# A change to a kernel

A Trainium2 kernel in raw Bass. Each change is traced through the code before it is run; then its result is given, and at the end why.

## The inputs

From the reference program:

~~~python
kernel_name = 'mk_perceiver_d1_seqx_r8_22f2fb'
~~~

The reference program's inputs, by name, type and shape:

~~~text
x: float32 [4, 128, 128]
ctx_1024: float32 [4, 2048, 128]
mask_Bx1xSxS2_if1: int32 [4, 1, 128, 2048]
L0_xattn_Wq: float32 [128, 128]
L0_xattn_bq: float32 [128]
L0_xattn_Wk: float32 [128, 128]
L0_xattn_bk: float32 [128]
L0_xattn_Wv: float32 [128, 128]
L0_xattn_bv: float32 [128]
L0_xattn_Wo: float32 [128, 128]
L0_xattn_bo: float32 [128]
L0_attn_wq: float32 [128, 128]
L0_attn_bq: float32 [128]
L0_attn_wk: float32 [128, 128]
L0_attn_bk: float32 [128]
L0_attn_wv: float32 [128, 128]
L0_attn_bv: float32 [128]
L0_ffn_W_exp: float32 [128, 512]
L0_ffn_b_exp: float32 [512]
L0_ffn_up_weights: float32 [9, 256, 2, 2]
L0_ffn_up_bias: float32 [512]
L0_ffn_down_weights: float32 [9, 256, 2, 2]
L0_ffn_W_con: float32 [512, 128]
L0_ffn_b_con: float32 [128]
L0_ffn_down_bias: float32 [128]
~~~

## The kernel

This version passes the check below. Parts that the changes do not touch are left out, as marked.

~~~python
from contextlib import ExitStack
import concourse.bass as bass
from concourse import mybir
F32 = mybir.dt.float32
BF16 = mybir.dt.bfloat16
I32 = mybir.dt.int32
ALU = mybir.AluOpType
ACT = mybir.ActivationFunctionType
# ... lines 9 to 19 stand in the diff
    KEYS = ctxT_in.shape[2]
    H, DK = 16, 8
    KT = KEYS // 128
    PAIRS = H // 2
    QUADS = H // 4
    G = B * QUADS
    CHUNKS = KEYS // 512
    WAVES = G * CHUNKS
    HID = w_exp.shape[1]
    HB = HID // 128
    STAGES = w_up.shape[0]
    VT = 3
    assert S == 128 and D == 128 and CHUNKS == 4 and HB == 4
    with ExitStack() as es:
        def sb(name, shape, dt=F32):
            return es.enter_context(nc.sbuf_tensor(name, shape, dt))
        def psum(name, shape):
            return es.enter_context(nc.psum_tensor(name, shape, F32))
        def sem(name):
            return es.enter_context(nc.semaphore(name))
# ... lines 40 to 50 left out
        ident = sb("ident", [128, 128])
# ... lines 52 to 59 left out
        ctxT = sb("ctxT", [128, 2, KEYS])
        kparts = sb("kparts", [128, 3, KEYS], BF16)
        krest = sb("krest", [128, 2, 512])
        kstack = sb("kstack", [128, 2, PAIRS, KEYS], BF16)
        qstack = sb("qstack", [128, PAIRS, B * S], BF16)
# ... lines 65 to 112 left out
        mask_sb = kstack[:, 0, :, :].rearrange("p a k -> p (a k)").bitcast(I32).rearrange("p (b k) -> p b k", b=B)
        g_mem = kstack[:].rearrange("p a b k -> p (a b k)").bitcast(F32)
        g_kT, g_keep, g_drop, g_s, g_pT, g_v, g_mask = (g_mem[:, KEYS * i:KEYS * i + KEYS] for i in range(7))
        g_q, g_qh, g_heads, g_negmax, g_sum = (g_mem[:, a:b] for a, b in (
# ... lines 117 to 121 left out
        in_x, in_x1, in_wq, in_wk, in_wv, in_rows, in_tail = map(sem, ("in_x", "in_x1", "in_wq", "in_wk", "in_wv", "in_rows", "in_tail"))
        in_ctx = [[sem(f"in_ctx{i}{c}") for c in range(CHUNKS)] for i in range(2)]
        in_block, in_ffn, in_row, row_out = sem("in_block"), sem("in_ffn"), sem("in_row"), sem("row_out")
        in_stage = [sem("in_stage0"), sem("in_stage1")]
        q_out = [sem("q_out0"), sem("q_out1")]
        q_in = [sem("q_in0"), sem("q_in1")]
        q_in_first = sem("q_in_first")
        k_out = [sem(f"k_out{c}") for c in range(CHUNKS)]
# ... lines 130 to 136 stand in the diff
        act = sem("act_chain")
        stage_done = sem("stage_done")
        consts = sem("consts")
        var_ready, rstd_ready, xn_ready, xnT_ps, xnT_ready, q_ps, qf_ready, q_split = map(
            sem, ("var_ready", "rstd_ready", "xn_ready", "xnT_ps", "xnT_ready", "q_ps", "qf_ready", "q_split"))
        k_ps, k1_ready, krest_ready, k2_ready, k3_ready, v_ps, v_ready, vt_ones = map(
            sem, ("k_ps", "k1_ready", "krest_ready", "k2_ready", "k3_ready", "v_ps", "v_ready", "vt_ones"))
        a_ps, a_max, pv_done = map(sem, ("a_ps", "a_max", "pv_done"))
        b_ps = [sem("b_ps0"), sem("b_ps1")]
        p_ready = [sem("p_ready0"), sem("p_ready1")]
        negmax_ready, mparts_ready, m_ps, m_ready = map(sem, ("negmax_ready", "mparts_ready", "m_ps", "m_ready"))
        oT_ready, o_ps, osum_ready, att_ready = map(sem, ("oT_ready", "o_ps", "osum_ready", "att_ready"))
        tail_ps, tail_sb, t_var, t_rs, x1v_ready, xo_ready, t_xn_ready, s_max_ready = map(
            sem, ("tail_ps", "tail_sb", "t_var", "t_rs", "x1v_ready", "xo_ready", "t_xn_ready", "s_max_ready"))
        up_b_ready, down_ready, out_bias_ready, up_ps, gelu_ready, dn_tps, w_dn_ready, dn_ps, y_ready = map(
            sem, ("up_b_ready", "down_ready", "out_bias_ready", "up_ps", "gelu_ready", "dn_tps", "w_dn_ready", "dn_ps", "y_ready"))
        mask_in = sem("mask_in")
        mask_read, low_ready, low_ps, low_read, flag_ready = map(
            sem, ("mask_read", "low_ready", "low_ps", "low_read", "flag_ready"))
        q_saved, g_in_q, g_in_mask, g_mask_read, g_k_ready, g_qh_ready, g_s_ps, g_max_ready, g_p_ready = map(
            sem, ("q_saved", "g_in_q", "g_in_mask", "g_mask_read", "g_k_ready", "g_qh_ready", "g_s_ps", "g_max_ready", "g_p_ready"))
        g_pT_ps, g_pT_ready, g_o_ps, g_o_read, g_dve = map(
            sem, ("g_pT_ps", "g_pT_ready", "g_o_ps", "g_o_read", "g_dve"))
        def chain_of(eng, s):
            n = [0]
            def link(ins, wait=True):
                n[0] += 1
                ins.then_inc(s, 1)
                if wait:
                    eng.wait_ge(s, n[0])
            return link
# ... lines 168 to 179 left out
        def shared_task(n, place):
            b, at = divmod(n, CHUNKS * QUADS)
# ... lines 182 to 217 left out
        bank_of, before, last = {}, {}, {}
        free_at = [0, 0, 0, 0]
        def give(task, bank, at):
# ... lines 221 to 224 left out
            free_at[bank] = at + turns(task)
# ... lines 226 to 230 left out
        at = 0
        for n in range(WAVES):
            for e in range(2):
                for task in (("key", n, e, 1), ("key", n, e, 0), shared_task(n, e)):
                    if task:
                        give(task, min(range(4), key=lambda i: free_at[i]), at)
                        at += 1
        for task in [("out", G - 1, "out", 0)] + [("tail", B - 1, what, 0) for what in TAIL]:
            give(task, 2, at)
        G_PREP = [("k", c) for c in range(CHUNKS)] + [("v", c) for c in range(CHUNKS)]
        general = [t for b in range(B, 2 * B) for t in [("prep", b) + p for p in G_PREP] + [("tail", b, what, 0) for what in TAIL]]
        before[general[0]] = (y_ready, B)
# ... lines 243 to 249 stand in the diff
        WARM, FILL, KEEP = 24, 28, 12
        UP_BANK = (ps_c[:, 0, :], ps_c[:, 1, :], ps_c[:, 2, :], ps_a[:, 3, :])
        DOWN_BANK = (ps_a[:, 0, :], ps_a[:, 1, :], ps_o[:], ps_m)
# ... lines 253 to 255 left out
        PIECES = [("blocks", 0)] + [("stage", n) for n in range(STAGES)] + [("row", 0)] + [("stage", n) for n in range(STAGES, 2 * STAGES)]
# ... lines 257 to 261 left out
        pieces_of[-1] = pieces_of[-1] + PIECES[at_piece:]
        def masked(eng):
# ... lines 264 to 284 stand in the diff
            part = Q_PART[s0]
            eng.wait_ge(q_split, 3 * i + part + 1)
            eng.dma_start(q_scratch[DK * s0:DK * (s0 + n), :, sl].rearrange("(s d) h c -> (d h) s c", s=n),
                          qparts[:, part:part + 1, sl].broadcast_to([128, n, S * (b1 - b0)])).then_inc(q_out[i], 16)
        def get_q(eng, i, heads, p0, p1, done):
            b0, b1 = PHASES[i]
            sl = slice(S * b0, S * b1)
            eng.wait_ge(zeros_ready[i], 1)
# ... lines 293 to 299 stand in the diff
                if b >= 2:
                    sp.wait_ge(v_ps, CHUNKS * (b - 2) + c + 1)
                    sp.wait_ge(k_ps, CHUNKS * (b - 2) + c + 1)
                sl = slice(512 * c, 512 * c + 512)
                sp.dma_start(ctxT[:, b % 2, sl], ctxT_in[b % B, :, sl]).then_inc(in_ctx[b % 2][c], 16)
            sp.dma_start(x_sb[:, 0, :], x[0]).then_inc(in_x, 16)
            load_ctx(0, 0)
            sp.dma_start(x_sb[:, 1:B, :], x[1:B].rearrange("b s d -> s b d")).then_inc(in_x1, 16)
            sp.dma_start(wq_sb[:], w_q).then_inc(in_wq, 16)
# ... lines 309 to 347 stand in the diff
                load_ctx(2, c)
            sp.dma_start(rows[:].rearrange("p r d -> p (r d)"), bias_rows.partition_broadcast(128)).then_inc(in_rows, 16)
# ... lines 350 to 375 stand in the diff
                for z in range(QUADS):
# ... lines 377 to 384 stand in the diff
                sp.dma_start(mask_sb[:, m, :], mask[m, 0]).then_inc(mask_in, 16)
            def store(turn):
                for b in range(B):
                    sp.wait_ge(y_ready, B * turn + b + 1)
                    sp.dma_start(out[b], y_sb[:, b, :]).then_inc(y_out, 16)
# ... lines 390 to 396 stand in the diff
                    if b >= 1:
                        sp.wait_ge(g_mask_read, b)
# ... lines 399 to 403 left out
        def _(gp):
            link = chain_of(gp, pool)
            link(nc.gpsimd.memset(ident[:], 0.0))
            link(nc.gpsimd.affine_select(out=ident[:], in_=ident[:], compare_op=ALU.not_equal, fill=1.0, base=0,
                                         pattern=[[-1, 128]], channel_multiplier=1))
# ... lines 409 to 415 stand in the diff
                sl = slice(512 * c, 512 * c + 512)
                nc.gpsimd.tensor_copy(kparts[:, 1, sl], krest[:, c % 2, :]).then_inc(k2_ready, 1)
            def split_third(b, c):
                n = CHUNKS * b + c
                gp.wait_ge(k2_ready, n + 1)
                sl = slice(512 * c, 512 * c + 512)
                nc.gpsimd.tensor_tensor(kparts[:, 0, sl], krest[:, c % 2, :], kparts[:, 1, sl],
                                        ALU.subtract).then_inc(k3_ready, 1)
            def split_max(g):
# ... lines 425 to 428 left out
                part = mparts[:, i, :, :].rearrange("q e (h c) -> q e h c", h=2)
                if g == 0:
                    gp.wait_ge(consts, 3)
                link(nc.gpsimd.tensor_copy(part[:, :, :, MAX_ROW], negmax[:, i, :, :]))
                link(nc.gpsimd.tensor_tensor(mrest[:, i, :, :], negmax[:, i, :, :], part[:, :, :, MAX_ROW], ALU.subtract))
                link(nc.gpsimd.tensor_copy(part[:, :, :, MAX_ROW + 1], mrest[:, i, :, :]))
                nc.gpsimd.tensor_tensor(part[:, :, :, MAX_ROW + 2], mrest[:, i, :, :], part[:, :, :, MAX_ROW + 1],
# ... lines 436 to 439 left out
            def add_value_bias(b):
                gp.wait_ge(in_rows, 16)
                nc.gpsimd.tensor_tensor(x1v[:], x1[:], rows[:, 1, :], ALU.add).then_inc(x1v_ready, 1)
            def load_stage(n):
                src = w_up[n] if n < STAGES else w_down[2 * STAGES - 1 - n]
                gp.dma_start(stage_w[:, n % 2, :], src.partition_broadcast(128)).then_inc(in_stage[n % 2], 16)
            def butterfly(s, by_row, y, turn, weights, done=None):
                weights = weights.rearrange("p (n s i j) -> p n i j s", s=s, i=2, j=2)
                parts, _, size = y.shape
                yr = y[:, turn % 2, :].rearrange("p (n i s) -> p n i s", i=2, s=s)
                shape = [parts, size // (2 * s), 2, s]
                first, second = (yr[:, :, e:e + 1, :].broadcast_to(shape) for e in range(2))
# ... lines 452 to 454 left out
                link(nc.gpsimd.tensor_tensor(va, w0, first, ALU.mult), wait=False)
                link(nc.gpsimd.tensor_tensor(vb, w1, second, ALU.mult))
                added = nc.gpsimd.tensor_tensor(y[:, (turn + 1) % 2, :], a, b, ALU.add)
                if done is None:
                    link(added)
                else:
                    added.then_inc(done, 1)
                    if turn + 2 < 2 * STAGES:
                        load_stage(turn + 2)
            def piece(what, n):
# ... lines 465 to 471 left out
                elif what == "row":
# ... lines 473 to 477 left out
                    for i in range(HB):
                        link(nc.gpsimd.tensor_copy(up_bcol[BLOCK * i:BLOCK * i + BLOCK, :],
                                                   row_y[:, (STAGES - INNER) % 2, :].rearrange("c (j k) -> c k j", k=4)[:, i, :]))
                    nc.gpsimd.tensor_tensor(up_bcol[:], up_bcol[:], ub_col[:], ALU.add).then_inc(up_b_ready, 1)
# ... lines 482 to 494 left out
            def split_q(i):
                sl = slice(S * PHASES[i][0], S * PHASES[i][1])
                gp.wait_ge(qf_ready, i + 1)
                nc.gpsimd.tensor_copy(qparts[:, 0, sl], qf[:, sl]).then_inc(q_split, 1)
                gp.wait_ge(q_split, 3 * i + 1)
                link(nc.gpsimd.tensor_tensor(qrest[:, sl], qf[:, sl], qparts[:, 0, sl], ALU.subtract))
                nc.gpsimd.tensor_copy(qparts[:, 1, sl], qrest[:, sl]).then_inc(q_split, 1)
                gp.wait_ge(q_split, 3 * i + 2)
                nc.gpsimd.tensor_tensor(qparts[:, 2, sl], qrest[:, sl], qparts[:, 1, sl], ALU.subtract).then_inc(q_split, 1)
# ... lines 504 to 508 left out
                split_third(0, c)
            nc.gpsimd.memset(mparts[:], 0.0).then_inc(consts, 1)
# ... lines 511 to 517 stand in the diff
            for c in range(CHUNKS - 1):
                split_second(1, c)
                split_third(1, c)
            K_AT = {wave // CHUNKS: task for (wave, place), task in PREP_AT.items() if task[2] == "k"}
            for g in range(G):
                b, z = divmod(g, QUADS)
# ... lines 524 to 533 left out
                if g == 0:
                    load_stage(0)
                    load_stage(1)
                    for i in range(1, QUADS):
# ... lines 538 to 540 left out
                if g == 2:
# ... lines 542 to 544 left out
                    nc.gpsimd.tensor_tensor(xo_sb[:], x_sb[:], rows[:, 0:1, :].broadcast_to([128, B, D]), ALU.add).then_inc(xo_ready, 1)
                    nc.gpsimd.tensor_tensor(out_bias[:], rows[:, 2, :], rows[:, 3, :], ALU.add).then_inc(out_bias_ready, 1)
# ... lines 547 to 555 left out
        def _(act_e):
            link = chain_of(act_e, act)
            def take(task, src):
                kind, b, what, c = task
                n = CHUNKS * b + c
                sl = slice(512 * c, 512 * c + 512)
                if what == "max":
                    act_e.wait_ge(m_ps, b + 1)
                    g_b, z = divmod(b, QUADS)
                    for h in range(2):
                        at = 64 * h + MAX_ROW
                        nc.scalar.copy(qstack[at:at + MROWS, 2 * z:2 * z + 2, S * g_b:S * g_b + S],
                                       src[at:at + MROWS, 0:128].bitcast(BF16).rearrange("m (e s) -> m e s", e=2)).then_inc(m_ready, 1)
                elif what == "k" and b >= B:
                    act_e.wait_ge(k_ps, n + 1)
                    nc.scalar.activation(g_kT[:, sl], src, ACT.Identity, bias=cols[:, 1:2]).then_inc(g_k_ready, 1)
                elif what == "v" and b >= B:
                    act_e.wait_ge(v_ps, n + 1)
                    nc.scalar.copy(g_v[:, sl], src).then_inc(v_ready, 1)
                elif what == "k":
                    act_e.wait_ge(k_ps, n + 1)
# ... lines 577 to 583 stand in the diff
                    if b >= VT:
                        act_e.wait_ge(pv_done, CHUNKS * QUADS * (b - VT + 1))
                    nc.scalar.copy(vt[:, b % VT, 4 * c:4 * c + 4, :, 0:DK],
                                   src.rearrange("p (t h d) -> p t h d", t=4, h=H)).then_inc(v_ready, 1)
                elif kind == "tail":
                    if what in ("project", "self_out"):
                        return
                    act_e.wait_ge(tail_ps, len(TAIL) * b + TAIL.index(what) + 1)
                    if what == "turn_att":
                        nc.scalar.activation(attT[:], src[:, 0:S], ACT.Identity, bias=cols[:, 2:3]).then_inc(tail_sb, 1)
                    elif what == "turn_x1":
                        nc.scalar.copy(t_xnT[:], src[:, 0:S]).then_inc(tail_sb, 1)
                    elif what == "qkv":
                        link(nc.scalar.activation(s_qT[:], src[:, 0:S], ACT.Identity, bias=abq_s[:], scale=float(D) ** -0.5), wait=False)
                        link(nc.scalar.activation(s_kT[:], src[:, S:2 * S], ACT.Identity, bias=cols[:, 4:5]), wait=False)
                        nc.scalar.copy(s_v[:], src[:, 2 * S:2 * S + D]).then_inc(tail_sb, 1)
                    elif what == "scores":
                        act_e.wait_ge(s_max_ready, b + 1)
                        nc.scalar.activation(s_p[:], src[:, 0:S], ACT.Exp, bias=s_negmax[:],
                                             accum_out=s_sum[:]).then_inc(tail_sb, 1)
                    elif what == "turn_p":
                        nc.scalar.copy(s_pT[:], src[:, 0:S]).then_inc(tail_sb, 1)
                    elif what == "turn_x2":
                        nc.scalar.copy(f_xnT[:, S * (b % B):S * (b % B) + S], src[:, 0:S]).then_inc(tail_sb, 1)
            def exp_half(n, e, h):
                act_e.wait_ge(b_ps[h], 2 * n + e + 1)
                if n >= 2 and (e, h) == (0, 1):
                    act_e.wait_ge(pv_done, n - 1)
                nc.scalar.activation(probs[:, n % 2, e, h, :], ring(("key", n, e, h)), ACT.Exp).then_inc(p_ready[h], 1)
            def take_outputs(g):
                act_e.wait_ge(pv_done, CHUNKS * (g + 1))
                if g >= 2:
                    act_e.wait_ge(o_ps, g - 1)
                nc.scalar.copy(oT[:, g % 2, :], ps_o[:, 0:S]).then_inc(oT_ready, 1)
            def take_xn(i):
                b0, b1 = PHASES[i]
                act_e.wait_ge(xnT_ps, i + 1)
                nc.scalar.copy(xnT[:, S * b0:S * b1], ps_o[:, S * b0:S * b1]).then_inc(xnT_ready, 1)
            act_e.dma_start(wk_sb[:], w_k).then_inc(in_wk, 16)
            act_e.dma_start(cols[:], bias_cols).then_inc(in_wk, 16)
            act_e.wait_ge(consts, 2)
# ... lines 625 to 649 stand in the diff
            take(("prep", 1, "k", 0), K1_BANK)
            for n in range(WAVES):
                g, c = divmod(n, CHUNKS)
# ... lines 653 to 670 left out
            def hidden(turn, i, j0, j1):
                b0, b1 = FFN_PHASES[i]
                sl = slice(S * b0, S * b1)
                act_e.wait_ge(up_b_ready, 1)
                for j in range(j0, j1):
                    act_e.wait_ge(up_ps, HB * (2 * turn + i) + j + 1)
                    nc.scalar.activation(f_h[:, j, sl], UP_BANK[j][:, sl], ACT.Gelu,
# ... lines 678 to 691 left out
            with masked(act_e):
                act_e.wait_ge(y_out, 16 * B)
                for b in range(B):
                    for what, c in G_PREP:
                        take(("prep", B + b, what, c), ps_m)
                    with act_e.Fori(0, H) as h:
                        n = h + H * b + 1
                        act_e.wait_ge(g_max_ready, n)
                        nc.scalar.activation(g_s, g_s, ACT.Exp, bias=g_negmax, accum_out=g_sum).then_inc(g_p_ready, 1)
                        act_e.wait_ge(g_pT_ps, n)
# ... lines 702 to 708 left out
        def _(ve):
            link = chain_of(ve, dve)
            def split_rest(b, c, src):
                n = CHUNKS * b + c
                sl = slice(512 * c, 512 * c + 512)
                ve.wait_ge(k1_ready, n + 1)
                if n >= 2:
                    ve.wait_ge(k3_ready, n - 1)
                nc.vector.scalar_tensor_tensor(out=krest[:, c % 2, :], in0=src, scalar=cols[:, 1:2],
                                               in1=kparts[:, 2, sl], op0=ALU.add, op1=ALU.subtract).then_inc(krest_ready, 1)
            def split_second(c):
                ve.wait_ge(krest_ready, c + 1)
                nc.vector.tensor_copy(kparts[:, 1, 512 * c:512 * c + 512], krest[:, c % 2, :]).then_inc(k2_ready, 1)
            def wave_max(m, e):
                g, c = divmod(m, CHUNKS)
                for h in range(2):
                    n = 4 * m + 2 * e + h
                    ve.wait_ge(a_ps, n + 1)
                    nc.vector.tensor_reduce(smax[:, g % 2, e, h, c:c + 1], ps_c[:, n % 3, :], AX.X, ALU.max).then_inc(a_max, 1)
# ... lines 728 to 733 left out
            def take_sums(g):
                ve.wait_ge(o_ps, g + 1)
                b, z = divmod(g, QUADS)
                src = ring(("out", g, "out", 0))[:, 0:128].rearrange("q (j d) -> q j d", j=4)[:, :, 0:DK + 1]
                nc.vector.tensor_copy(osum[:, b % 2, 4 * z:4 * z + 4, :], src).then_inc(osum_ready, 1)
            def normalise(b):
                if b < B:
                    ve.wait_ge(osum_ready, QUADS * (b + 1))
# ... lines 742 to 748 left out
            def take(task, src):
# ... lines 750 to 760 left out
                if what == "project":
# ... lines 762 to 765 left out
                    nc.vector.tensor_tensor(x1[:], src[:, 0:D], xo_sb[:, b % B, :], ALU.add).then_inc(tail_sb, 1)
                    ve.wait_ge(tail_sb, len(TAIL) * b + TAIL.index(what) + 1)
                    tail_stats(x1[:])
                elif what == "scores":
                    nc.vector.tensor_reduce(s_negmax[:], src[:, 0:S], AX.X, ALU.max, negate=True).then_inc(s_max_ready, 1)
                elif what == "self_out":
                    nc.vector.scalar_tensor_tensor(out=x2[:, b % B, :], in0=src[:, 0:D], scalar=s_rsum[:], in1=x1v[:],
                                                   op0=ALU.mult, op1=ALU.add).then_inc(tail_sb, 1)
# ... lines 774 to 783 left out
            def search_mask(b):
                ve.wait_ge(mask_in, 16 * B)
                nc.vector.tensor_reduce(mask_min[:, b:b + 1], mask_sb[:, b, :], AX.X, ALU.min,
                                        apply_absolute_value=True).then_inc(mask_read, 1)
            def lowest_mask():
                ve.wait_ge(mask_read, B)
                nc.vector.tensor_reduce(mask_low[:], mask_min[:], AX.X, ALU.min).then_inc(low_ready, 1)
            def set_flag():
                ve.wait_ge(low_ps, 1)
                nc.vector.tensor_reduce(flag_f[:], ps_o[0:1, 0:128], AX.X, ALU.min).then_inc(low_read, 1)
                ve.wait_ge(low_read, 1)
                nc.vector.tensor_scalar(flag[:], flag_f[:], 0.0, None, ALU.is_equal).then_inc(flag_ready, 1)
            def take_q(i):
                sl = slice(S * PHASES[i][0], S * PHASES[i][1])
                ve.wait_ge(q_ps, i + 1)
                nc.vector.tensor_scalar(qf[:, sl], ps_m[:, sl], cols[:, 0:1], float(DK) ** -0.5, ALU.add, ALU.mult).then_inc(qf_ready, 1)
            def split_q(i):
                sl = slice(S * PHASES[i][0], S * PHASES[i][1])
                ve.wait_ge(qf_ready, i + 1)
                nc.vector.tensor_copy(qparts[:, 0, sl], qf[:, sl]).then_inc(q_split, 1)
                ve.wait_ge(q_split, 3 * i + 1)
                link(nc.vector.tensor_tensor(qrest[:, sl], qf[:, sl], qparts[:, 0, sl], ALU.subtract))
                nc.vector.tensor_copy(qparts[:, 1, sl], qrest[:, sl]).then_inc(q_split, 1)
                ve.wait_ge(q_split, 3 * i + 2)
                nc.vector.tensor_tensor(qparts[:, 2, sl], qrest[:, sl], qparts[:, 1, sl], ALU.subtract).then_inc(q_split, 1)
            def stats_x(i):
                b0, b1 = PHASES[i]
                ve.wait_ge((in_x, in_x1)[i], 16)
                for b in range(b0, b1):
                    link(nc.vector.bn_stats(stats[:, b, :], x_sb[:, b, :]), wait=(b == b1 - 1))
                for b in range(b0, b1):
                    link(nc.vector.bn_aggr(moments[:, b, :], stats[:, b, :]), wait=(b == b1 - 1))
                nc.vector.tensor_scalar_add(moments[:, b0:b1, 1], moments[:, b0:b1, 1], EPS).then_inc(var_ready, 1)
            def norm_x(i):
                b0, b1 = PHASES[i]
                ve.wait_ge(rstd_ready, i + 1)
                for b in range(b0, b1):
# ... lines 821 to 827 stand in the diff
            ve.wait_ge(in_wk, 32)
            split_rest(0, 0, K_BANK[0])
            split_second(0)
# ... lines 831 to 844 left out
            for n in range(WAVES):
                g, c = divmod(n, CHUNKS)
                b, z = divmod(g, QUADS)
# ... lines 848 to 853 left out
                if between and between[0] == "out":
                    take_sums(between[1])
                    if between[1] % QUADS == QUADS - 1:
                        normalise(between[1] // QUADS)
# ... lines 858 to 879 left out
            def add_bias(b0, b1):
                link(nc.vector.tensor_tensor(x2b[:, b0:b1, :], x2[:, b0:b1, :],
                                             out_bias[:].unsqueeze(1).broadcast_to([128, b1 - b0, D]), ALU.add))
            def result(turn, b):
                ve.wait_ge(dn_ps, B * turn + b + 1)
                nc.vector.tensor_tensor(y_sb[:, b, :], DOWN_BANK[b][:, 0:D], x2b[:, b, :], ALU.add).then_inc(y_ready, 1)
# ... lines 886 to 899 left out
                for b in range(B):
                    result(turn, b)
# ... lines 902 to 908 stand in the diff
                    nc.vector.tensor_scalar(g_drop, g_mask.bitcast(I32), 0.0, None, ALU.is_equal).then_inc(g_mask_read, 1)
                    ve.wait_ge(g_mask_read, b + 1)
                    link(nc.vector.tensor_scalar(g_keep, g_drop, -1.0, 1.0, ALU.mult, ALU.add))
                    LINKS = 2 * CHUNKS
                    with ve.Fori(0, H) as h:
                        n = h + H * b + 1
                        nc.vector.tensor_scalar(g_qh, g_q[:, S * b:S * b + S], g_heads[:, bass.ds(h, 1)], None,
                                                ALU.mult).then_inc(g_qh_ready, 1)
                        ve.wait_ge(g_s_ps, n)
                        for c in range(CHUNKS):
                            sl = slice(512 * c, 512 * c + 512)
                            nc.vector.tensor_tensor(g_s[:, sl], g_bank(c), g_keep[:, sl], ALU.mult).then_inc(g_dve, 1)
                            ve.wait_ge(g_dve, (n - 1) * LINKS + 2 * c + 1)
                            nc.vector.scalar_tensor_tensor(out=g_s[:, sl], in0=g_drop[:, sl], scalar=-1e9, in1=g_s[:, sl],
                                                           op0=ALU.mult, op1=ALU.add).then_inc(g_dve, 1)
                        ve.wait_ge(g_dve, n * LINKS)
                        nc.vector.tensor_reduce(g_negmax, g_s, AX.X, ALU.max, negate=True).then_inc(g_max_ready, 1)
                        ve.wait_ge(g_o_ps, n)
                        sums = osum[:, b % 2, :, :]
                        nc.vector.tensor_copy(sums[:, bass.ds(h, 1), 0:DK], ps_m[:, 0:DK].unsqueeze(1)).then_inc(g_o_read, 1)
                        nc.vector.tensor_copy(sums[:, bass.ds(h, 1), DK:DK + 1], g_sum.unsqueeze(1)).then_inc(g_o_read, 1)
                    ve.wait_ge(g_o_read, 2 * H * (b + 1))
# ... lines 931 to 935 left out
        def _(pe):
            def put(task, dst):
                kind, b, what, c = task
                n = CHUNKS * b + c
                if what == "out":
                    pe.wait_ge(oT_ready, b + 1)
                    nc.tensor.transpose(dst[:, 0:128], oT[:, b % 2, :], ident[:]).then_inc(o_ps, 1)
                elif what == "max":
                    pe.wait_ge(mparts_ready, b + 1)
                    for e in range(2):
                        ins = nc.tensor.transpose(dst[:, 64 * e:64 * e + 64].bitcast(BF16), mparts[:, b % 2, e, :], identb[:])
                    ins.then_inc(m_ps, 1)
                elif what == "down":
                    pe.wait_ge(stage_done, 2 * STAGES)
                    for j in range(HB):
                        ins = nc.tensor.transpose(dst[:, 128 * j:128 * j + 128], down_y[:, 0, 128 * j:128 * j + 128], ident[:])
                    ins.then_inc(dn_tps, 1)
                elif what == "k":
                    pe.wait_ge(in_ctx[b % 2][c], 16 * (b // 2 + 1))
                    pe.wait_ge(in_wk, 32)
                    nc.tensor.matmul(dst, wk_sb[:], ctxT[:, b % 2, 512 * c:512 * c + 512], start=True, stop=True).then_inc(k_ps, 1)
                elif what == "v":
                    pe.wait_ge(in_ctx[b % 2][c], 16 * (b // 2 + 1))
                    pe.wait_ge(in_wv, 16)
                    for t in range(4):
                        key = 512 * c + 128 * t
                        ins = nc.tensor.matmul(dst[:, 128 * t:128 * t + 128], ctxT[:, b % 2, key:key + 128], wv_sb[:],
                                               start=True, stop=True)
                    ins.then_inc(v_ps, 1)
                elif what == "turn_att":
                    pe.wait_ge(att_ready, b + 1)
                    nc.tensor.transpose(dst[:, 0:S], att[:], ident[:]).then_inc(tail_ps, 1)
                elif what == "project":
                    pe.wait_ge(in_tail, 64)
                    nc.tensor.matmul(dst[:, 0:D], attT[:], wo_sb[:], start=True, stop=True).then_inc(tail_ps, 1)
                elif what in ("turn_x1", "turn_x2"):
                    pe.wait_ge(t_xn_ready, 2 * b + 1 + (what == "turn_x2"))
                    nc.tensor.transpose(dst[:, 0:S], t_xn[:], ident[:]).then_inc(tail_ps, 1)
                elif what == "qkv":
                    nc.tensor.matmul(dst[:, 0:S], aq_sb[:], t_xnT[:], start=True, stop=True)
                    nc.tensor.matmul(dst[:, S:2 * S], ak_sb[:], t_xnT[:], start=True, stop=True)
                    nc.tensor.matmul(dst[:, 2 * S:2 * S + D], t_xnT[:], av_sb[:], start=True, stop=True).then_inc(tail_ps, 1)
                elif what == "scores":
                    nc.tensor.matmul(dst[:, 0:S], s_qT[:], s_kT[:], start=True, stop=True).then_inc(tail_ps, 1)
                elif what == "turn_p":
                    nc.tensor.transpose(dst[:, 0:S], s_p[:], ident[:]).then_inc(tail_ps, 1)
                elif what == "self_out":
                    nc.tensor.matmul(dst[:, 0:D], s_pT[:], s_v[:], start=True, stop=True).then_inc(tail_ps, 1)
            def put_shared(task, dst=ps_m):
# ... lines 985 to 987 left out
                put(task, dst)
            def by_query(m, e, h):
                g, c = divmod(m, CHUNKS)
                b, z = divmod(g, QUADS)
                p = 2 * z + e
# ... lines 993 to 1010 stand in the diff
                g, c = divmod(n, CHUNKS)
                b, z = divmod(g, QUADS)
                p = 2 * z + e
                if c == 0:
# ... lines 1015 to 1021 stand in the diff
                                           qstack[at, p, S * b:S * b + S], start=True, stop=True)
                ins.then_inc(b_ps[h], 1)
            def pair_by_key(n, e):
                g, c = divmod(n, CHUNKS)
                b, z = divmod(g, QUADS)
                if c == 0 and e == 0:
                    pe.wait_ge(m_ready, 2 * (g + 1))
                for h in (1, 0):
                    pe.wait_ge(*before["key", n, e, h])
# ... lines 1031 to 1037 stand in the diff
                            ins.then_inc(b_ps[h], 1)
            def outputs(n):
                g, c = divmod(n, CHUNKS)
                b, z = divmod(g, QUADS)
# ... lines 1042 to 1050 left out
                for t in range(4):
                    for e in range(2):
                        for h in range(2):
                            j = 2 * e + h
                            ins = nc.tensor.matmul(ps_o[32 * j:32 * j + DK + 1, 0:S], vt[:, b % VT, 4 * c + t, 4 * z + j, :],
# ... lines 1056 to 1058 left out
            def turn_xn(i):
                for b in range(*PHASES[i]):
                    pe.wait_ge(xn_ready, b + 1)
                    ins = nc.tensor.transpose(ps_o[:, S * b:S * b + S], xn[:, b, :], ident[:])
                ins.then_inc(xnT_ps, 1)
            def project_q(i):
                sl = slice(S * PHASES[i][0], S * PHASES[i][1])
                pe.wait_ge(xnT_ready, i + 1)
                nc.tensor.matmul(ps_m[:, sl], wq_sb[:], xnT[:, sl], start=True, stop=True).then_inc(q_ps, 1)
            def keep_clock(n, dst):
                for i in range(n):
                    nc.tensor.transpose(dst.bitcast(BF16), identb[:], identb[:])
# ... lines 1071 to 1142 left out
            def last_tail(turn):
# ... lines 1144 to 1147 left out
                for what in TAIL:
# ... lines 1149 to 1153 left out
                    elif what == "turn_x1":
                        if turn == 0:
                            pe.wait_ge(low_ready, 1)
                            nc.tensor.transpose(ps_o[0:1, 0:128], mask_low[:], ident[:]).then_inc(low_ps, 1)
# ... lines 1158 to 1169 left out
            with masked(pe):
                for b in range(B):
# ... lines 1172 to 1175 left out
                    with pe.Fori(0, H) as h:
                        n = h + H * b + 1
# ... lines 1178 to 1182 left out
                        for t in range(KT):
                            ins = nc.tensor.transpose(g_bank(t // 4)[:, 128 * (t % 4):128 * (t % 4) + 128],
                                                      g_s[:, 128 * t:128 * t + 128], ident[:])
                        ins.then_inc(g_pT_ps, 1)
                        pe.wait_ge(g_pT_ready, n)
                        for t in range(KT):
                            ins = nc.tensor.matmul(ps_m[:, 0:DK], g_pT[:, 128 * t:128 * t + 128],
                                                   g_v[:, bass.ds(h * DK + D * t, DK)], start=(t == 0), stop=(t == KT - 1))
                        ins.then_inc(g_o_ps, 1)
                    pe.wait_ge(g_o_read, 2 * H * (b + 1))
# ... lines 1193 to 1195 left out
def kernel(**inputs):
    import numpy as np
    import concourse.bacc as bacc
    from concourse.bass_utils import run_bass_kernel_spmd
    def arr(name):
        return np.asarray(inputs[name])
    def flat(a):
        return a.reshape(1, -1)
    heads, dk = 16, 8
    perm = np.arange(heads * dk).reshape(heads, dk).T.reshape(-1)
    w_up = arr("L0_ffn_up_weights")
    stages = len(w_up)
    w_up = w_up.reshape(stages, -1)
    width = w_up.shape[1] // 2
    inner, span = 5, 32
    arrays = {
# ... lines 1212 to 1218 stand in the diff
        "w_block": w_up[:inner].reshape(inner, width // span, 2 * span).transpose(1, 0, 2),
        "w_row": w_up[inner:].reshape(stages - inner, width // (2 * span), span, 4).transpose(2, 0, 1, 3).reshape(span, stages - inner, -1),
# ... lines 1221 to 1228 stand in the diff
    nc = bacc.Bacc("TRN2", target_bir_lowering=False, num_devices=1)
    aps = [nc.dram_tensor(f"in_{n}", a.shape, mybir.dt.from_np(a.dtype), kind="ExternalInput").ap() for n, a in arrays.items()]
    shape = arrays["x"].shape
# ... lines 1232 to 1238 stand in the diff
    got = run_bass_kernel_spmd(nc, [{f"in_{n}": a for n, a in arrays.items()}], core_ids=[0])
    return got.results[0]["out_x"]
~~~

## The check

Each version is built for the chip and then run in the instruction-level simulator with its race detector on. The run must end, and the outputs must be finite and agree with the reference within bounds. A version can fail by a data race, a semaphore race, a deadlock, NaN or inf, wrong values, a read of memory that it has not written, or a refusal by the build. The simulator fills memory that was never written with NaN and refuses most reads of bytes that still belong to an earlier tile.

## Change 1, to the kernel above

~~~diff
--- before.py
+++ after.py
@@ -9,11 +9,12 @@
 AX = mybir.AxisListType
 EPS = 1e-5
 MAX_ROW, MROWS = 0, 3
-ROW = (3, 11, 19, 27, 35, 43)
-ROWS = 51
+SLOTS, FOOT = 48, 8
+MEM_ROWS = SLOTS + FOOT
+SLOT_ROW = (64 - SLOTS, 64 + FOOT)
+HEAD_ROWS = (slice(0, 64), slice(64, 64 + MEM_ROWS))
 K_PART = (2, 1, 0, 0, 1, 0)
 Q_PART = (0, 0, 0, 2, 1, 1)
-K_LOADS = ((3, 32, 0), (35, 16, 8))
 def perceiver_block(nc, x, ctxT_in, mask, w_q, w_k, w_v, w_o, a_wqT, a_wkT, a_wvT, w_exp, b_exp, w_up, w_block, w_row,
                     up_bias, w_down, w_conT, bias_cols, bias_rows, out, q_scratch, k_scratch, q_full, row_scratch):
     B, S, D = x.shape
@@ -130,7 +131,7 @@
         k_in_first = [sem(f"k_in_first{c}") for c in range(CHUNKS)]
         k_in = [[sem(f"k_in{i}{z}") for z in range(QUADS)] for i in range(2)]
         zeros_ready = [sem("zeros_ready0"), sem("zeros_ready1")]
-        ones_ready = sem("ones_ready")
+        ones_ready, ones_out = sem("ones_ready"), sem("ones_out")
         y_out = sem("y_out")
         dve = sem("dve_chain")
         pool = sem("pool_chain")
@@ -243,7 +244,7 @@
         for task, earlier in zip(general[1:], general):
             before[task] = freed_by(earlier)
         def k_loaded(b, z):
-            return k_in[b % 2][z], 64 * (b // 2 + ((b % 2, z) != (0, 0)))
+            return k_in[b % 2][z], 16 * (b // 2 + ((b % 2, z) != (0, 0)))
         def ring(task):
             return ps_a[:, bank_of[task], :]
         PHASES = ((0, 1), (1, B))
@@ -264,21 +265,22 @@
             eng.wait_ge(flag_ready, 1)
             return eng.If(eng.value_load(flag[:], min_val=0, max_val=1) == 1)
         block = es.enter_context(nc.Block())
-        def put_k(eng, b, c, slot):
-            eng.wait_ge(*((k3_ready, CHUNKS * b + c + 1) if slot == 0 else (k1_ready, CHUNKS * b + c + 1)))
+        def put_ones(eng, b):
+            eng.wait_ge(ones_ready, 1)
+            dst = k_scratch[b].rearrange("(p e) r k -> e p r k", e=2)[0][:, SLOTS:MEM_ROWS, :]
+            eng.dma_start(dst, kstack[0:PAIRS, 0, 0:1, :].broadcast_to([PAIRS, FOOT, KEYS])).then_inc(ones_out, 16)
+        def put_k(eng, b, c, part):
+            eng.wait_ge((k1_ready, k2_ready, k3_ready)[part], CHUNKS * b + c + 1)
             sl = slice(512 * c, 512 * c + 512)
-            src = kparts[:, 0:2, sl] if slot == 0 else kparts[:, 2:3, sl].broadcast_to([128, 2, 512])
-            eng.dma_start(k_scratch[b, 8 * slot:8 * slot + 16, :, sl].rearrange("(i d) h k -> (d h) i k", i=2), src).then_inc(k_out[c], 16)
-        def get_k(eng, b, z, c0, c1, done, heads=(0, 1)):
-            if b < 2:
-                eng.wait_ge(ones_ready, QUADS * b + z + 1)
+            for s in range(len(K_PART)):
+                if K_PART[s] == part:
+                    eng.dma_start(k_scratch[b, :, DK * s:DK * s + DK, sl], kparts[:, 2 - part, sl]).then_inc(k_out[c], 16)
+        def get_k(eng, b, z, c0, c1, done):
+            eng.wait_ge(ones_out, 16 * (b + 1 if b < 2 else B))
             for c in range(c0, c1):
-                eng.wait_ge(k_out[c], 32 * (b + 1))
-            for row, n, r in K_LOADS:
-                for h in heads:
-                    src = k_scratch[b, r:r + n, :, 512 * c0:512 * c1].rearrange("r (z e h) k -> r z e h k", z=QUADS, e=2)
-                    eng.dma_start(kstack[64 * h + row:64 * h + row + n, b % 2, 2 * z:2 * z + 2, 512 * c0:512 * c1],
-                                  src[:, z, :, h, :]).then_inc(done, 16)
+                eng.wait_ge(k_out[c], 96 * (b + 1))
+            src = k_scratch[b].rearrange("(p e) r k -> (e r) p k", e=2)[0:MEM_ROWS + SLOTS, 2 * z:2 * z + 2, 512 * c0:512 * c1]
+            eng.dma_start(kstack[SLOT_ROW[0]:SLOT_ROW[1] + SLOTS, b % 2, 2 * z:2 * z + 2, 512 * c0:512 * c1], src).then_inc(done, 16)
         def put_q(eng, i, s0, n):
             b0, b1 = PHASES[i]
             sl = slice(S * b0, S * b1)
@@ -293,7 +295,7 @@
             eng.wait_ge(q_out[i], 48)
             for h in heads:
                 src = q_scratch[:, 2 * p0:2 * p1, sl].rearrange("r (p h) c -> r p h c", h=2)
-                eng.dma_start(qstack[64 * h + ROW[0]:64 * h + ROWS, p0:p1, sl], src[:, :, h, :]).then_inc(done, 16)
+                eng.dma_start(qstack[SLOT_ROW[h]:SLOT_ROW[h] + SLOTS, p0:p1, sl], src[:, :, h, :]).then_inc(done, 16)
         @block.sync
         def _(sp):
             def load_ctx(b, c):
@@ -309,39 +311,46 @@
             for c in range(1, CHUNKS):
                 load_ctx(0, c)
             sp.dma_start(wv_sb[:], w_v).then_inc(in_wv, 16)
+            put_ones(sp, 0)
+            put_k(sp, 0, 0, 1)
             put_q(sp, 0, 0, 3)
-            put_k(sp, 0, 0, 0)
+            put_k(sp, 0, 0, 2)
             put_q(sp, 0, 4, 2)
             put_q(sp, 0, 3, 1)
-            get_k(sp, 0, 0, 0, 1, k_in_first[0], (0,))
-            put_k(sp, 0, 1, 0)
+            put_k(sp, 0, 1, 1)
+            get_k(sp, 0, 0, 0, 1, k_in_first[0])
+            put_k(sp, 0, 1, 2)
             get_q(sp, 0, (0,), 0, 2, q_in_first)
+            put_k(sp, 0, 2, 1)
+            put_k(sp, 0, 2, 2)
+            put_k(sp, 0, 3, 1)
+            get_k(sp, 0, 0, 1, 2, k_in_first[1])
+            put_k(sp, 0, 3, 2)
             for c in range(2, CHUNKS):
-                put_k(sp, 0, c, 0)
-            for c in range(1, CHUNKS):
-                get_k(sp, 0, 0, c, c + 1, k_in_first[c], (0,))
+                get_k(sp, 0, 0, c, c + 1, k_in_first[c])
             get_q(sp, 0, (0,), 2, PAIRS, q_in[0])
-            get_k(sp, 0, 1, 0, CHUNKS, k_in[0][1], (0,))
+            get_k(sp, 0, 1, 0, CHUNKS, k_in[0][1])
             for c in range(CHUNKS):
                 load_ctx(1, c)
-            get_k(sp, 0, 2, 0, CHUNKS, k_in[0][2], (0,))
+            get_k(sp, 0, 2, 0, CHUNKS, k_in[0][2])
+            put_ones(sp, 1)
             sp.dma_start(block_y[:, 0, :], b_exp.rearrange("o (p c) -> (o p) c", p=BLOCKS)).then_inc(in_block, 16)
             sp.dma_start(block_w[:], w_block).then_inc(in_block, 16)
-            get_k(sp, 0, 3, 0, CHUNKS, k_in[0][3], (0,))
-            for slot in (2, 0):
-                put_k(sp, 1, 0, slot)
+            get_k(sp, 0, 3, 0, CHUNKS, k_in[0][3])
+            for part in range(3):
+                put_k(sp, 1, 0, part)
             for c in range(2):
                 load_ctx(2, c)
             for c in range(1, CHUNKS - 1):
-                for slot in (2, 0):
-                    put_k(sp, 1, c, slot)
+                for part in range(3):
+                    put_k(sp, 1, c, part)
             put_q(sp, 1, 0, 3)
             put_q(sp, 1, 4, 2)
             put_q(sp, 1, 3, 1)
             sp.dma_start(q_full, qf[:]).then_inc(q_saved, 16)
             sp.dma_start(up_y[:, 0, :], w_exp).then_inc(in_ffn, 16)
-            for slot in (2, 0):
-                put_k(sp, 1, CHUNKS - 1, slot)
+            for part in range(3):
+                put_k(sp, 1, CHUNKS - 1, part)
             get_q(sp, 1, (0, 1), 0, PAIRS, q_in[1])
             get_k(sp, 1, 0, 0, CHUNKS, k_in[1][0])
             for c in range(2, CHUNKS):
@@ -350,26 +359,28 @@
             get_k(sp, 1, 1, 0, CHUNKS, k_in[1][1])
             for dst, src in ((wo_sb, w_o), (aq_sb, a_wqT), (ak_sb, a_wkT), (av_sb, a_wvT)):
                 sp.dma_start(dst[:], src).then_inc(in_tail, 16)
-            for slot in (2, 0):
-                put_k(sp, 2, 0, slot)
+            for b in range(2, B):
+                put_ones(sp, b)
+            for part in range(3):
+                put_k(sp, 2, 0, part)
             sp.dma_start(down_y[:, STAGES % 2, :], w_conT).then_inc(in_ffn, 16)
             sp.dma_start(row_w[:], w_row).then_inc(in_ffn, 16)
             sp.dma_start(ub_col[:], up_bias).then_inc(in_ffn, 16)
             get_k(sp, 1, 2, 0, CHUNKS, k_in[1][2])
             for c in range(2):
                 load_ctx(3, c)
-            for slot in (2, 0):
-                put_k(sp, 2, 1, slot)
+            for part in range(3):
+                put_k(sp, 2, 1, part)
             get_k(sp, 1, 3, 0, CHUNKS, k_in[1][3])
             for c in range(2, CHUNKS):
                 load_ctx(3, c)
-            for slot in (2, 0):
-                put_k(sp, 2, 2, slot)
+            for part in range(3):
+                put_k(sp, 2, 2, part)
             sp.wait_ge(row_out, 16)
             sp.dma_start(row_y[:, 0, :], row_scratch.rearrange("o (p c) -> c (o p)", c=BLOCK),
                          allow_slow_non_contiguous=True).then_inc(in_row, 16)
-            for slot in (2, 0):
-                put_k(sp, 2, CHUNKS - 1, slot)
+            for part in range(3):
+                put_k(sp, 2, CHUNKS - 1, part)
             for b in range(2, B):
                 for h in range(2):
                     sp.wait_ge(b_ps[h], 2 * CHUNKS * QUADS * (b - 1))
@@ -377,8 +388,8 @@
                     get_k(sp, b, z, 0, CHUNKS, k_in[b % 2][z])
                 if b + 1 < B:
                     for c in range(CHUNKS):
-                        for slot in (2, 0):
-                            put_k(sp, b + 1, c, slot)
+                        for part in range(3):
+                            put_k(sp, b + 1, c, part)
             for h in range(2):
                 sp.wait_ge(b_ps[h], 2 * CHUNKS * QUADS * (B - 1))
             for m in range(B):
@@ -390,7 +401,7 @@
             store(0)
             with masked(sp):
                 sp.wait_ge(y_out, 16 * B)
-                sp.dma_start(g_q, q_full).then_inc(g_in_q, 16)
+                sp.dma_start(g_q, q_full.rearrange("(d h) c -> h d c", h=H)).then_inc(g_in_q, 16)
                 for b in range(B):
                     for c in range(CHUNKS):
                         load_ctx(B + b, c)
@@ -409,7 +420,7 @@
             nc.gpsimd.tensor_copy(identb[:], ident[:]).then_inc(consts, 1)
             nc.gpsimd.memset(neg_half[:], -0.5).then_inc(consts, 1)
             def set_ones(i, z):
-                nc.gpsimd.memset(kstack[0:64 + MROWS, i, 2 * z:2 * z + 2, :].bitcast(F32), 1.0019378662109375).then_inc(ones_ready, 1)
+                nc.gpsimd.memset(kstack[0:SLOT_ROW[0], i, 2 * z:2 * z + 2, :].bitcast(F32), 1.0019378662109375).then_inc(ones_ready, 1)
             def split_second(b, c):
                 n = CHUNKS * b + c
                 gp.wait_ge(krest_ready, n + 1)
@@ -511,7 +522,7 @@
             gp.wait_ge(xn_ready, B)
             for z in range(1, QUADS):
                 set_ones(0, z)
-            nc.gpsimd.memset(qstack[0:64 + MROWS, :, S:B * S].bitcast(F32), 0.0).then_inc(zeros_ready[1], 1)
+            nc.gpsimd.memset(qstack[0:SLOT_ROW[1], :, S:B * S].bitcast(F32), 0.0).then_inc(zeros_ready[1], 1)
             split_q(1)
             set_ones(1, 0)
             split_max(0)
@@ -577,7 +588,7 @@
                     if b == 0:
                         act_e.wait_ge(in_wk, 32)
                     else:
-                        act_e.wait_ge(k_out[c], 32 * b)
+                        act_e.wait_ge(k_out[c], 96 * b)
                     nc.scalar.activation(kparts[:, 2, sl], src, ACT.Identity, bias=cols[:, 1:2]).then_inc(k1_ready, 1)
                 elif what == "v":
                     act_e.wait_ge(v_ps, n + 1)
@@ -625,25 +636,19 @@
             nc.scalar.activation(table_row[:], neg_half[:, 0:1], ACT.Exp)
             take(("prep", 0, "k", 0), K_BANK[0])
             take_xn(0)
-            put_k(act_e, 0, 0, 2)
+            put_k(act_e, 0, 0, 0)
             for c in range(1, CHUNKS):
                 take(("prep", 0, "k", c), K_BANK[c])
-                put_k(act_e, 0, c, 2)
+                put_k(act_e, 0, c, 0)
             link(nc.scalar.mul(abq_s[:], cols[:, 3:4], float(D) ** -0.5))
             act_e.wait_ge(vt_ones, 1)
             take(("prep", 0, "v", 0), V_BANK[0])
-            get_k(act_e, 0, 0, 0, 1, k_in_first[0], (1,))
             get_q(act_e, 0, (1,), 0, 2, q_in_first)
             for c in range(1, CHUNKS):
                 take(("prep", 0, "v", c), V_BANK[c])
-            for c in range(1, CHUNKS):
-                get_k(act_e, 0, 0, c, c + 1, k_in_first[c], (1,))
             get_q(act_e, 0, (1,), 2, PAIRS, q_in[0])
-            get_k(act_e, 0, 1, 0, CHUNKS, k_in[0][1], (1,))
             take_xn(1)
-            get_k(act_e, 0, 2, 0, CHUNKS, k_in[0][2], (1,))
             take(("prep", 1, "v", 0), V_BANK[0])
-            get_k(act_e, 0, 3, 0, CHUNKS, k_in[0][3], (1,))
             take(("prep", 1, "v", 1), V_BANK[1])
             take(("max", 0, "max", 0), ps_m)
             take(("prep", 1, "v", 2), V_BANK[2])
@@ -821,7 +826,7 @@
                     nc.vector.tensor_scalar(xn[:, b, :], x_sb[:, b, :], moments[:, b, 0:1], rstd[:, b:b + 1],
                                             ALU.subtract, ALU.mult).then_inc(xn_ready, 1)
             nc.vector.memset(vt[:, :, :, :, DK:DK + 1], 1.0).then_inc(vt_ones, 1)
-            nc.vector.memset(qstack[0:64 + MROWS, :, 0:S].bitcast(F32), 0.0).then_inc(zeros_ready[0], 1)
+            nc.vector.memset(qstack[0:SLOT_ROW[1], :, 0:S].bitcast(F32), 0.0).then_inc(zeros_ready[0], 1)
             stats_x(0)
             norm_x(0)
             stats_x(1)
@@ -902,7 +907,7 @@
             last_tail(0)
             with masked(ve):
                 ve.wait_ge(y_out, 16 * B)
-                link(nc.vector.tensor_reduce(g_heads, ident[:].rearrange("p (d h) -> p h d", d=DK), AX.X, ALU.add))
+                link(nc.vector.tensor_reduce(g_heads, ident[:].rearrange("p (h d) -> p h d", d=DK), AX.X, ALU.add))
                 ve.wait_ge(g_in_q, 16)
                 for b in range(B):
                     ve.wait_ge(g_in_mask, 16 * (b + 1))
@@ -993,18 +998,21 @@
                 if (e, h) == (0, 0):
                     if g == 0:
                         if c == 0:
+                            pe.wait_ge(ones_ready, 1)
                             pe.wait_ge(q_in_first, 32)
-                        pe.wait_ge(k_in_first[c], 64)
+                        pe.wait_ge(k_in_first[c], 16)
                     elif c == 0:
                         if g == 1:
                             pe.wait_ge(q_in[0], 32)
+                        if b < 2:
+                            pe.wait_ge(ones_ready, QUADS * b + z + 1)
                         pe.wait_ge(*k_loaded(b, z))
                         if (b, z) == (1, 0):
                             pe.wait_ge(q_in[1], 32)
                 n = 4 * m + 2 * e + h
                 if n >= 3:
                     pe.wait_ge(a_max, n - 2)
-                at = slice(64 * h, 64 * h + ROWS)
+                at = HEAD_ROWS[h]
                 nc.tensor.matmul(ps_c[:, n % 3, :], qstack[at, p, S * b:S * b + S],
                                  kstack[at, b % 2, p, 512 * c:512 * c + 512], start=True, stop=True).then_inc(a_ps, 1)
             def by_key(n, e, h):
@@ -1015,7 +1023,7 @@
                     pe.wait_ge(m_ready, 2 * (g + 1))
                 pe.wait_ge(*before["key", n, e, h])
                 dst = ring(("key", n, e, h))
-                at = slice(64 * h, 64 * h + ROWS)
+                at = HEAD_ROWS[h]
                 for t in range(4):
                     key = 512 * c + 128 * t
                     ins = nc.tensor.matmul(dst[:, 128 * t:128 * t + 128], kstack[at, b % 2, p, key:key + 128],
@@ -1031,7 +1039,7 @@
                 for t in range(4):
                     key = 512 * c + 128 * t
                     for h in (1, 0):
-                        at = slice(64 * h, 64 * h + ROWS)
+                        at = HEAD_ROWS[h]
                         ins = nc.tensor.matmul(ring(("key", n, e, h))[:, 128 * t:128 * t + 128], kstack[at, b % 2, 2 * z + e, key:key + 128],
                                                qstack[at, 2 * z + e, S * b:S * b + S], start=True, stop=True)
                         if t == 3:
@@ -1212,7 +1220,7 @@
         "x": arr("x"),
         "ctxT": arr("ctx_1024").transpose(0, 2, 1),
         "mask": arr("mask_Bx1xSxS2_if1"),
-        "w_q": arr("L0_xattn_Wq")[:, perm], "w_k": arr("L0_xattn_Wk")[:, perm], "w_v": arr("L0_xattn_Wv"), "w_o": arr("L0_xattn_Wo"),
+        "w_q": arr("L0_xattn_Wq")[:, perm], "w_k": arr("L0_xattn_Wk"), "w_v": arr("L0_xattn_Wv"), "w_o": arr("L0_xattn_Wo"),
         "a_wqT": arr("L0_attn_wq").T, "a_wkT": arr("L0_attn_wk").T, "a_wvT": arr("L0_attn_wv").T,
         "w_exp": arr("L0_ffn_W_exp"), "b_exp": flat(arr("L0_ffn_b_exp")),
         "w_up": w_up,
@@ -1221,8 +1229,8 @@
         "up_bias": arr("L0_ffn_up_bias").reshape(-1, 128).T,
         "w_down": arr("L0_ffn_down_weights").reshape(len(arr("L0_ffn_down_weights")), -1),
         "w_conT": arr("L0_ffn_W_con").T,
-        "bias_cols": np.stack([arr("L0_xattn_bq")[perm], arr("L0_xattn_bk")[perm]]
-                              + [arr(n) for n in ("L0_xattn_bv", "L0_attn_bq", "L0_attn_bk")], axis=1),
+        "bias_cols": np.stack([arr("L0_xattn_bq")[perm]]
+                              + [arr(n) for n in ("L0_xattn_bk", "L0_xattn_bv", "L0_attn_bq", "L0_attn_bk")], axis=1),
         "bias_rows": np.concatenate([arr(n) for n in ("L0_xattn_bo", "L0_attn_bv", "L0_ffn_b_con", "L0_ffn_down_bias")]),
     }
     arrays = {n: np.ascontiguousarray(a) for n, a in arrays.items()}
@@ -1232,7 +1240,7 @@
     keys = arrays["ctxT"].shape[2]
     out = nc.dram_tensor("out_x", shape, F32, kind="ExternalOutput").ap()
     q_scratch = nc.dram_tensor("q_scratch", (48, heads, shape[0] * shape[1]), BF16).ap()
-    k_scratch = nc.dram_tensor("k_scratch", (shape[0], 32, heads, keys), BF16).ap()
+    k_scratch = nc.dram_tensor("k_scratch", (shape[0], heads, MEM_ROWS, keys), BF16).ap()
     q_full = nc.dram_tensor("q_full", (128, shape[0] * shape[1]), F32).ap()
     row_scratch = nc.dram_tensor("row_scratch", arrays["b_exp"].shape, F32).ap()
     perceiver_block(nc, *aps, out, q_scratch, k_scratch, q_full, row_scratch)
~~~

### Trace

1. Hunks in order.
- Constants: ROW/ROWS/K_LOADS go; SLOTS 48, FOOT 8, MEM_ROWS 56, SLOT_ROW (16, 72), HEAD_ROWS 0:64 and 64:120.
- New semaphore `ones_out`.
- `k_loaded` counts 16 per load.
- `put_ones` is new; `put_k` goes by part; `get_k` is one DMA of both heads.
- `get_q` targets rows 16 and 72.
- The sync queue is reordered, with `put_ones` added.
- `g_q` load permuted.
- `set_ones` covers 0:16; qstack memsets cover 0:72.
- k_out wait is 96*b.
- The scalar queue loses its `get_k` calls.
- `g_heads` is regrouped.
- PE gains `ones_ready` waits; k_in_first waits for 16; matmul rows use HEAD_ROWS.
- Host: w_k and bk unpermuted; k_scratch is (B, 16, 56, KEYS).

2. Row map of kstack. `get_k` writes `kstack[16:120]`, 104 partitions; the source `(e r)` sliced `[0:104]` is 56+48. Merging e and r is regular, because e steps 56*KEYS and r has 56 rows of KEYS. So partitions 16..63 get the even head's 48 slots, 64..71 its foot, 72..119 the odd head's slots. With `set_ones` on 0..15, every row of 0:64 and 64:120 has a writer. The odd heads' foot in DRAM is unwritten, but it starts at merged row 104, which the slice excludes.

3. Row map of qstack. The memsets zero 0..71; `get_q` then writes 16..63 and 72..119, and `eng.wait_ge(zeros_ready[i], 1)` orders it behind the memset. The max rows are 0..2 and 64..66, against ones in kstack. Rows 3..15 and 67..71 are zero against ones, so they add nothing. No row of either matmul operand stays unwritten.

4. Slot pairing. K_PART (2,1,0,0,1,0): part 0 serves s=2,3,5; part 1 serves s=1,4; part 2 serves s=0. `kparts[:, 2 - part]` picks 2 (the leading bf16), 1, 0, matching k1, k2, k3 readiness. Q_PART (0,0,0,2,1,1) is unchanged, so the six products stay the same. Slot s occupies rows 8s..8s+7 on both sides, with d inside.

5. Head order. K partitions are now h*8+d, by the unpermuted w_k and bk. The destination `k_scratch[b, :, 8s:8s+8, sl]` runs h then d then key, the same flat order. qf remains d*16+h and `put_q` still splits it as `(d h)`. Pairs: head 2p+e in K, `(p h)` in Q; equal. In the masked branch, `q_full.rearrange("(d h) c -> h d c", h=H)` gives row h*8+d, and `g_heads` groups `p (h d)`; both agree with g_kT.

6. Is the `put_k` DMA legal with a destination of [16,8,512] and a source of [128,512]? Element counts agree, 65536 each, and flat order agrees. The source keeps its 128 partitions in dim 0, so the skill's warning about later dims stepping partitions does not bite as written. The `g_q` load has the same form, [16,8,B*S] into [128,B*S]. All printed DMAs of the passing code match shape for shape, so this acceptance is not demonstrated; the Trainium skill does not say whether a builder wants equal shapes. This stays the open risk.

7. k_out counts. For (b=0, c=0): the scalar queue gives 3×16, sync gives 2×16 for part 1 and 16 for part 2, total 96. `get_k` waits `96 * (b + 1)`, the full sum, so the page's warning about partial counts of DMAs sharing a semaphore is met. Batch 1 puts begin after sync has passed the get_k waits for all four chunks at 96; batch 2 puts follow `get_k(sp, 1, 0, 0, CHUNKS, ...)` with 192; batch 3 follows the batch 2 gets at 288. No later increment can stand in for an earlier one.

8. kparts reuse. `act_e.wait_ge(k_out[c], 96 * b)` precedes the overwrite of part 2. Writers of parts 1 and 0 follow through k1_ready, krest_ready and k2_ready. All six DMA reads are thereby finished.

9. `put_ones`. Source `kstack[0:8, 0, 0:1, :]` is pair 0 of slot 0, written by the first `set_ones`; the call for (0,0) is in left-out lines, but the visible calls are (0,1..3) and then (1,0), and the old waits counted QUADS*b+z+1. Shapes [8,8,KEYS] match. Only a source is repeated, which the DMA page permits. ones_out: get_k of batch 0 waits for 16 before put 1 is issued; get_k(1,0) waits for 32 before puts 2 and 3; batches 2 and 3 wait for 64. Later waits for 32 on the same queue are already satisfied. Could the mask load overwrite the source? It is issued after the 64 wait, so no.

10. PE ordering of the ones. get_k no longer waits for `ones_ready`, but it writes partitions from 16 up, disjoint from the memset. PE waits for 1 at g=0, 2..4 for z=1..3, 5..8 for batch 1. Batches 2 and 3 reuse rows already ordered. The mask load's overwrite of rows 0..15 follows b_ps, which PE raised after those waits.

11. Load counts. k_in_first[c] receives one DMA, 16. k_in[0][0]: batch 2 waits 16*(1+0)=16, its first load. k_in[0][1]: 16 for batch 0, 32 for batch 2. k_in[1][0]: 16, then 32. q_in_first and q_in[0] still receive one DMA from each of sync and scalar, 32.

12. Deadlock. Sync meets ones_ready, q_split, k2 and k3 of chunk 0, more q_split, k2 of chunk 1, then k_out[0]. Their producers need context, wk, x and wq loads, all issued earlier. get_k for chunk 1 comes after `put_k(sp, 0, 1, 2)`; chunks 2 and 3 come after `put_k(sp, 0, 3, 2)`. The scalar engine's part 0 waits only for its own k1_ready. Removing its get_k calls removes waits without removing counted increments, since step 11's totals need only sync's. The left-out gpsimd lines before the first `set_ones` cannot be checked, though the old sync get_k also needed that count.

13. Matmul legality. Operands start at 0 with 64 rows and at 64 with 56 rows, both operands from the same slice; both starts are among the allowed 0/32/64/96. PSUM banks are unchanged. Scratch grows only in DRAM.

14. Weighing. Layout, counts and orders all close. The riskiest new access is the one-DMA `get_k` of foot and slots, closed by `eng.wait_ge(ones_out, ...)` and the 96 wait. The residual risk is a shape check in the builder on `put_k` and `g_q`, used twice in a form that looks intended. A pass is expected; otherwise a build refusal.

Verdict before the run: it passes the check (chance of passing: 77 in 100).

### Result

The version passed the check. It also gave the right result on a Trainium2 chip.

## Why change 1 passed

A near version failed with a semaphore race:

~~~text
SemaphoreRace: SP (I-283) waits for semaphore $145 ones_out >= 48, which can be met by SP (I-210) (incremented it to 48) and also by SP (I-212) (incremented it to 64): on hardware the wait may pass after either.
~~~

From that version to this one:

~~~diff
--- before.py
+++ after.py
@@ -277,5 +277,5 @@
                     eng.dma_start(k_scratch[b, :, DK * s:DK * s + DK, sl], kparts[:, 2 - part, sl]).then_inc(k_out[c], 16)
         def get_k(eng, b, z, c0, c1, done):
-            eng.wait_ge(ones_out, 16 * (b + 1))
+            eng.wait_ge(ones_out, 16 * (b + 1 if b < 2 else B))
             for c in range(c0, c1):
                 eng.wait_ge(k_out[c], 96 * (b + 1))
~~~

The easiest place to break was `ones_out`, one semaphore shared by four DMAs on the sync queue. `put_ones(sp, 0)` is followed by gets waiting for 16 before `put_ones(sp, 1)` is issued, and `get_k(sp, 1, 0, ...)` waits for 32 before the loop `for b in range(2, B)` issues puts 2 and 3. Those two go out back to back with no `ones_out` wait between them.

Under `16 * (b + 1)`, batch 2 would wait for 48 with both in flight. The message names exactly this: `ones_out >= 48` can be met by I-210 or by I-212. The DMA page gives the reason: up to 16 engines raise a semaphore separately, so a later DMA's early increments can fill an earlier one's count. 48 then need not mean that batch 2's foot rows have landed in `k_scratch`. What this does on a chip was not run.

`16 * (b + 1 if b < 2 else B)` makes batches 2 and 3 wait for 64, the sum of all four puts, which only full completion reaches. The waits for 16 and 32 are exact, because each first passes before the next put is issued; repeats on the same queue are already met.

The trace in hindsight. The forecast was right. Step 9 decided it: it set each `ones_out` wait against the puts then issued and found 16, 32 and 64. It did not say that puts 2 and 3 fly together, which is why 48 would fail.

Step 12 is false in order: "Sync meets ones_ready, q_split, k2 and k3 of chunk 0". `put_k(sp, 0, 0, 1)` stands before `put_q(sp, 0, 0, 3)`, so the order is `ones_ready`, `k2_ready`, `q_split`, `k3_ready`. Its conclusion stands.

Steps 9 and 12 rested on left-out lines for the first `set_ones`. The result settles that, and step 6's doubt: the builder accepts `put_k` and the `g_q` load with unequal shapes of equal element count, and the values that pass through `put_k` are right. Whether the masked branch, which holds the `g_q` load, was taken in the run is not shown.

To carry over. When several DMAs raise one semaphore, check for the first wait on each count whether a later DMA that is not ordered after the increments the wait counts can already be in flight; if so, of that semaphore's counts only one that includes every such DMA proves that the earlier one has landed.
